# A change to a kernel

A Trainium2 kernel in Tile for eight cores. Each change is traced through the code before it is run; then its result is given, and at the end why.

## The kernel

This version passes the check below.

~~~python
import numpy as np
import ml_dtypes
from concourse import mybir
import concourse.bass as bass
A = mybir.AluOpType
F = mybir.ActivationFunctionType
X = mybir.AxisListType
bf = mybir.dt.bfloat16
f32 = mybir.dt.float32
f32r = mybir.dt.float32r
f16 = mybir.dt.float16
ALL = ("core_a", "core_b", "hbm")
G8 = [list(range(8))]
def input_shard_spec():
    return {
        "L0_attn_hidden_states": (ALL, None, None),
        "L0_c": (ALL, None),
        "L0_ffn_w_gate": (ALL, None, None),
        "L0_ffn_w_up": (ALL, None, None),
        "L0_ffn_w_down": (ALL, None, None),
    }
def _consts():
    half = 32
    inv = (1.0 / np.float32(150000.0) ** (np.arange(half, dtype=np.float32) * np.float32(2.0) / np.float32(64))).astype(np.float32)
    t = np.arange(256, dtype=np.float32)
    fr = (t[:, None] * inv[None, :]).astype(np.float32)
    cos = np.tile(np.cos(fr).T.astype(np.float32), (4, 1))
    sin = np.tile(np.sin(fr).T.astype(np.float32), (4, 1))
    rope = np.concatenate([cos, sin], 1).astype(np.float32)
    idf = np.eye(128, dtype=np.float32)
    tri = (np.arange(128)[:, None] < np.arange(128)[None, :]).astype(np.float32)
    iota = np.repeat(np.arange(48, dtype=np.float32), 8)[None, :].repeat(128, 0)
    cb = np.concatenate([tri, np.ones((128, 128), np.float32), idf, iota], 1).astype(ml_dtypes.bfloat16)
    slot = np.arange(384)
    rep = np.zeros((4, 32, 2, 3, 128), np.float32)
    for r in range(2):
        for t in range(3):
            rep[:, 8 * r + slot[128 * t:128 * t + 128] // 48, r, t, np.arange(128)] = 1
    rep = rep.reshape(128, -1).astype(ml_dtypes.bfloat16)
    srow = (slot % 48).reshape(3, 128).T.astype(np.float32)
    m = np.zeros((8, 8), np.float32)
    for r in range(8):
        m[r, :r] = 1.0 / 128
    msk = np.tile(m.reshape(1, 64), (128, 1))
    cf = np.concatenate([idf, srow, -srow, msk], 1).astype(np.float32)
    return rope, cb, rep, cf
def kernel(tc, ins, outs):
    nc = tc.nc
    out = outs[0]
    ins = {k: v[tuple(slice(None) for _ in v.shape)] for k, v in ins.items()}
    rope_n, cb_n, rep_n, cf_n = _consts()
    rope_d = nc.inline_tensor(rope_n, name="c_rope")
    cb_d = nc.inline_tensor(cb_n, name="c_bf")
    rep_d = nc.inline_tensor(rep_n, name="c_rep")
    cf_d = nc.inline_tensor(cf_n, name="c_f")
    V, S, P, T = nc.vector, nc.scalar, nc.gpsimd, nc.tensor
    with tc.sbuf_pool(name="w", bufs=1) as wp, tc.sbuf_pool(name="act", bufs=1) as ap:
        def load(name, shape, src, dt=bf, eng=None):
            t = wp.tile(shape, dt, name=name)
            (eng or nc.sync).dma_start(out=t[:], in_=src)
            return t
        wmod = ins["L0_wmod"].rearrange("(k p) n -> p k n", p=128)
        cT = load("cT", [128, 2], ins["L0_c"][0].rearrange("(k p) -> p k", p=128), eng=nc.scalar)
        xs = load("xs", [128, 2, 256], ins["L0_attn_hidden_states"][0].rearrange("(t p) m -> p t m", p=128))
        brow = wp.tile([1, 3584], bf, name="brow")
        bqv = ins["L0_attn_bq"].rearrange("(b j t) d -> b t j d", b=2, j=4)
        wm = wp.tile([128, 2, 1536], bf, name="wm")
        nc.sync.dma_start(out=wm[:, :, 0:512], in_=wmod[:, :, 0:512])
        cf = load("cf", [128, 198], cf_d[:, :], f32)
        for b in range(2):
            nc.gpsimd.dma_start(out=brow[:, 1024 * b:1024 * b + 1024].rearrange("o (t j d) -> o t j d", t=4, j=4), in_=bqv[b].unsqueeze(0))
        nc.gpsimd.dma_start(out=brow[:, 2048:2560], in_=ins["L0_attn_bk"].rearrange("h d -> (h d)").unsqueeze(0))
        wk = load("wk", [128, 2, 512], ins["L0_attn_Wk"].rearrange("(k p) h d -> p k (h d)", p=128))
        rope = load("rope", [128, 2, 256], rope_d[:, :].rearrange("p (a t) -> p a t", a=2), f32)
        wq = wp.tile([128, 2, 2, 4, 256], bf, name="wq")
        wqs = ins["L0_attn_Wq"].rearrange("(k p) (b j t) d -> p k b t j d", p=128, b=2, j=4)
        def loadq(b, t):
            for k in range(2):
                nc.sync.dma_start(out=wq[:, k, b, t].rearrange("p (j d) -> p j d", j=4), in_=wqs[:, k, b, t])
        loadq(0, 0)
        wv = load("wv", [128, 2, 512], ins["L0_attn_Wv"].rearrange("(k p) h d -> p k (h d)", p=128))
        nc.sync.dma_start(out=brow[:, 2560:3072], in_=ins["L0_attn_bv"].rearrange("h d -> (h d)").unsqueeze(0))
        loadq(0, 1)
        sink = load("sink", [128, 32], ins["L0_attn_sinks"].unsqueeze(0).to_broadcast([128, 32]))
        loadq(0, 2)
        for i in range(2):
            nc.sync.dma_start(out=brow[:, 3072 + 256 * i:3328 + 256 * i], in_=ins["L0_attn_bo"].unsqueeze(0))
        loadq(0, 3)
        for t in range(4):
            loadq(1, t)
        wo = load("wo", [128, 16, 256], ins["L0_attn_Wo"].rearrange("(c a) d m -> (a d) c m", a=2))
        nc.sync.dma_start(out=wm[:, :, 512:1536], in_=wmod[:, :, 512:1536])
        cb = load("cb", [128, 768], cb_d[:, :])
        gw = load("gw", [128, 2, 64], ins["L0_ffn_gate_w"].rearrange("(k p) e -> p k e", p=128))
        ebias = load("ebias", [128, 64], ins["L0_ffn_bias"].unsqueeze(0).to_broadcast([128, 64]))
        wsg = load("wsg", [128, 2, 96], ins["L0_ffn_ws_gate"].rearrange("(k p) f -> p k f", p=128))
        wsu = load("wsu", [128, 2, 96], ins["L0_ffn_ws_up"].rearrange("(k p) f -> p k f", p=128))
        wsd = load("wsd", [96, 256], ins["L0_ffn_ws_down"][:, :])
        rep = load("rep", [128, 6, 128], rep_d[:, :].rearrange("e (k r) -> e k r", k=6))
        weg = load("weg", [128, 8, 2, 96], ins["L0_ffn_w_gate"].rearrange("e (k p) f -> p e k f", p=128))
        weu = load("weu", [128, 8, 2, 96], ins["L0_ffn_w_up"].rearrange("e (k p) f -> p e k f", p=128))
        wed = load("wed", [96, 8, 256], ins["L0_ffn_w_down"].rearrange("e f m -> f e m"))
        idf = cf[:, 0:128]
        srow = cf[:, 128:131]
        nsrow = cf[:, 131:134]
        tri = cb[:, 0:128]
        ones_b = cb[:, 128:256]
        idb = cb[:, 256:384]
        iota48 = cb[:, 384:768].rearrange("p (s e) -> p s e", e=8)
        h2all = ap.tile([128, 8, 512], bf, name="h2all")
        posall = ap.tile([128, 8, 24], bf, name="posall")
        totall = ap.tile([128, 8, 64], bf, name="totall")
        yall = [ap.tile([128, 8, 256], bf, name="yall%d" % i) for i in range(3)]
        outall = [ap.tile([128, 8, 256], bf, name="outall%d" % i) for i in range(2)]
        pid = nc.gpsimd.partition_id()
        with tc.collective(
            replica_groups=G8,
            shared_outs=[h2all[:], posall[:], totall[:]] + [y[:] for y in yall] + [o[:] for o in outall],
            sems=7,
        ) as cc:
            with tc.psum_pool(name="psA", bufs=1) as ps, tc.sbuf_pool(name="actA", bufs=1) as apa:
                attn_and_x1(nc, tc, ap, apa, ps, ins, dict(
                    cT=cT, xs=xs, cf=cf, wm=wm, brow=brow, wk=wk, rope=rope, wq=wq, wv=wv, sink=sink, wo=wo, idf=idf,
                    idb=idb, ones_b=ones_b, pid=pid, gw=gw, ebias=ebias), out_d := {})
            with tc.psum_pool(name="psB", bufs=1) as ps, tc.sbuf_pool(name="actB", bufs=1, reuse_waits="tile") as apb:
                moe(nc, tc, apb, ps, cc, out, dict(
                    out_d, idf=idf, idb=idb, tri=tri, cb=cb, ones_b=ones_b, iota48=iota48, srow=srow, nsrow=nsrow, xs=xs,
                    wsg=wsg, wsu=wsu, wsd=wsd, rep=rep, weg=weg, weu=weu, wed=wed, h2all=h2all,
                    posall=posall, totall=totall, yall=yall, outall=outall))
def attn_and_x1(nc, tc, gp, ap, ps, ins, c, res):
    order = {mybir.EngineType.PE, mybir.EngineType.Activation, mybir.EngineType.DVE, mybir.EngineType.Pool}
    with tc.manual_schedule(engines=order):
        part2 = _attn(nc, tc, gp, ap, ps, ins, c, res)
    safe_attention(nc, tc, ap, ps, c, res["fb"], res)
    with tc.manual_schedule(engines=order):
        part2()
def safe_attention(nc, tc, ap, ps, c, a, res):
    V, S, P, T = nc.vector, nc.scalar, nc.gpsimd, nc.tensor
    idh, o, vaug, one1, brow, oT = a["idh"], a["o"], a["vaug"], a["one1"], a["brow"], a["oT"]
    nbad = nc.values_load(a["bad"][0:1, 0:1], min_val=0, max_val=8192)
    with tc.If(nbad != 0):
        msk = ap.tile([128, 2, 256], f32, name="fb_msk")
        P.memset(msk[:], 0.0)
        P.affine_select(msk[:, 0], msk[:, 0], pattern=[[-1, 256]], compare_op=A.is_ge, fill=-1e30, base=128, channel_multiplier=1)
        P.affine_select(msk[:, 1], msk[:, 1], pattern=[[1, 256]], compare_op=A.is_ge, fill=-1e30, base=0, channel_multiplier=-1)
        sinkf = ap.tile([128, 32], f32, name="fb_sink")
        V.tensor_copy(sinkf[:], c["sink"][:])
        with tc.For_i(0, 2) as b:
            with tc.For_i(0, 4) as t:
                bs, ts_ = bass.ds(b, 1), bass.ds(t, 1)
                st = {}
                for nm, idx in (("qrh", bass.ds(b * 4 + t, 1)), ("qrl", bass.ds(b * 4 + t, 1)), ("krh", bs), ("krl", bs)):
                    st[nm] = ap.tile([128, 2, 256], f16, tag="fb_" + nm, bufs=1, name="fb_" + nm)
                    V.tensor_copy(st[nm][:].rearrange("p w k -> p (w k)"), a[nm][:, idx].rearrange("p a w k -> p (a w k)"))
                for j in range(4):
                    r = slice(32 * j, 32 * j + 32)
                    sq = ps.tile([128, 2, 256], f32, tag="pj", bufs=2, name="fb_s")
                    for qt in range(2):
                        n = 0
                        for qx, kx in ((st["qrh"], st["krh"]), (st["qrl"], st["krh"]), (st["qrh"], st["krl"])):
                            for w in range(2):
                                T.matmul(sq[:, qt], qx[r, w, qt * 128:qt * 128 + 128], kx[r, w, :], start=n == 0, stop=n == 5)
                                n += 1
                    sm = ap.tile([128, 2, 256], f32, tag="fb_sm", bufs=1, name="fb_sm")
                    V.scalar_tensor_tensor(sm[:], sq[:], 0.125, msk[:], A.mult, A.add)
                    sk = ap.tile([128, 1], f32, tag="fb_sk", bufs=1, name="fb_sk")
                    V.tensor_copy(sk[:], sinkf[:, bass.ds(b * 16 + t + 4 * j, 1)])
                    mx = ap.tile([128, 2], f32, tag="fb_mx", bufs=1, name="fb_mx")
                    V.tensor_reduce(mx[:], sm[:], X.X, A.max)
                    V.tensor_scalar(mx[:], mx[:], sk[:], -1.0, A.max, A.mult)
                    den = ap.tile([128, 2], f32, tag="fb_den", bufs=1, name="fb_den")
                    se = ap.tile([128, 2], f32, tag="fb_se", bufs=1, name="fb_se")
                    for qt in range(2):
                        S.activation(sm[:, qt], sm[:, qt], F.Exp, bias=mx[:, qt:qt + 1])
                        S.activation(se[:, qt:qt + 1], sk[:], F.Exp, bias=mx[:, qt:qt + 1])
                    V.tensor_reduce(den[:], sm[:], X.X, A.add)
                    V.tensor_tensor(den[:], den[:], se[:], A.add)
                    V.reciprocal(den[:], den[:])
                    pn = ap.tile([128, 2, 256], f16, tag="fb_p", bufs=1, name="fb_p")
                    V.tensor_tensor(pn[:], sm[:], den[:].unsqueeze(2).to_broadcast([128, 2, 256]), A.mult)
                    pt = ps.tile([128, 2, 2, 128], f16, tag="av", bufs=1, name="fb_pt")
                    for kt in range(2):
                        for qt in range(2):
                            T.transpose(pt[:, kt, qt], pn[:, qt, kt * 128:kt * 128 + 128], idh[:])
                    pT = ap.tile([128, 2, 2, 128], f16, tag="fb_pT", bufs=1, name="fb_pT")
                    S.activation(pT[:], pt[:], F.Copy)
                    av = ps.tile([128, 2, 64], f32, tag="pj", bufs=2, name="fb_av")
                    for qt in range(2):
                        for kt in range(2):
                            T.matmul(av[:, qt], pT[:, kt, qt], vaug[:, kt, bass.ds(b * 4 + j, 1), 0:64].rearrange("p a b -> p (a b)"), start=kt == 0, stop=kt == 1)
                    V.tensor_copy(o[:, :, bs, j, ts_, :].rearrange("p a b c d -> p a (b c d)"), av[:])
        T.matmul(a["acc"][:], one1[:, 0:128], brow[:, 3072:3584], start=True, stop=False, skip_group_check=True)
        with tc.For_i(0, 2) as b:
            for t in (0, 2):
                po = ps.tile([128, 4, 2, 128], f16, tag="pj", bufs=2, name="fb_po")
                for j in range(4):
                    for qt in range(2):
                        T.transpose(po[:, j, qt], o[:, qt, bass.ds(b, 1), j, t:t + 2, :].rearrange("p c a d -> p (c a d)"), idh[:])
                for j in range(4):
                    S.activation(oT[:, bass.ds(b * 8 + 2 * j + t // 2, 1), :].rearrange("p a k -> p (a k)"), po[:, j].rearrange("p q k -> p (q k)"), F.Copy)
                for j in range(4):
                    ch = bass.ds(b * 8 + 2 * j + t // 2, 1)
                    for qt in range(2):
                        T.matmul(a["acc"][:, qt * 256:(qt + 1) * 256], oT[:, ch, qt * 128:(qt + 1) * 128].rearrange("p a k -> p (a k)"),
                                 c["wo"][:, ch].rearrange("p a k -> p (a k)"), start=False, stop=False, skip_group_check=True)
def _attn(nc, tc, gp, ap, ps, ins, c, res):
    V, S, P, T = nc.vector, nc.scalar, nc.gpsimd, nc.tensor
    idf = c["idf"]
    def pj(name, shape=(128, 512), dt=f32):
        return ps.tile(list(shape), dt, tag="pj", bufs=2, name=name)
    mhalf = gp.tile([128, 2], f32, name="mhalf")
    mrow = gp.tile([128, 8], f32, name="mrow")
    mmat = gp.tile([128, 8, 128], bf, name="mmat")
    hidz = gp.tile([96, 10, 128], bf, name="hidz")
    off = gp.tile([128, 8, 8], f32, name="off")
    onec = gp.tile([128, 1], f32, name="onec")
    gwf = gp.tile([128, 2, 64], f32, name="gwf")
    ebias2 = gp.tile([128, 64], f32, name="ebias2")
    modc2 = gp.tile([128, 4], f32, name="modc2")
    P.memset(mhalf[:], -0.5)
    one1 = ap.tile([1, 256], bf, name="one1")
    V.memset(one1[:], 1.0)
    wrm = ap.tile([128, 512], bf, name="wrm")
    V.memset(wrm[:], 0.0)
    wrs = ap.tile([128, 1], f32, name="wrs")
    V.memset(wrs[:], 0.0)
    S.activation(wrs[:], wrs[:], F.Exp)
    pw0 = ps.tile([128, 512], f32, tag="av", bufs=1, name="pw0")
    def warm(k, n=512):
        for _ in range(k):
            T.matmul(pw0[:, 0:n], wrm[:, 0:128], wrm[:, 0:n], start=True, stop=True)
    warm(8)
    vaug = ap.tile([128, 2, 8, 66], f16, name="vaug")
    P.memset(vaug[:, :, :, 64:66], 1.0)
    xs = c["xs"]
    st = ap.tile([128, 2, 6], f32, name="st")
    mv = ap.tile([128, 2, 2], f32, name="mv")
    ve = ap.tile([128, 2], f32, name="ve")
    rs = ap.tile([128, 2], f32, name="rs")
    xn = ap.tile([128, 2, 256], f32, name="xn")
    th = ap.tile([128, 2], f32, name="th")
    S.activation(th[:], c["cT"][:], F.Tanh, scale=0.5)
    sil = ap.tile([128, 2], f32, name="sil")
    silh = ap.tile([128, 2, 2], f16, name="silh")
    V.bn_stats(st[:, 0], xs[:, 0])
    V.scalar_tensor_tensor(sil[:], th[:], 1.0, c["cT"][:], A.add, A.mult)
    V.tensor_scalar(silh[:, :, 0], sil[:], 0.5, None, A.mult)
    V.scalar_tensor_tensor(silh[:, :, 1], sil[:], 0.5, silh[:, :, 0], A.mult, A.subtract)
    V.bn_stats(st[:, 1], xs[:, 1])
    for t in range(2):
        V.bn_aggr(mv[:, t], st[:, t])
    V.tensor_scalar(ve[:], mv[:, :, 1], 1e-5, None, A.add)
    P.tensor_tensor(rs[:], ve[:], mhalf[:], A.pow)
    pm = pj("pm")
    for i in range(4):
        n = 0
        for k in range(2):
            for hl in range(2):
                T.matmul(pm[:, i:i + 1], c["wm"][:, k, i * 128:(i + 1) * 128], silh[:, k, hl:hl + 1], start=n == 0, stop=n == 3)
                n += 1
    modc = ap.tile([128, 4], f32, name="modc")
    V.tensor_copy(modc[:, 0:2], pm[:, 0:2])
    V.tensor_scalar(modc[:, 2:4], pm[:, 2:4], 1.0, None, A.add)
    brow = c["brow"]
    pb = ps.tile([128, 512], f32, tag="acc", bufs=1, name="pb")
    for i in range(20):
        b, r = (i // 8, i % 8) if i < 16 else ((i - 16) // 2, (i - 16) % 2)
        base = (b * 1024 + (r // 2) * 256 + r % 2) if i < 16 else (2048 + 256 * b + r)
        T.matmul(pb[:, i:1 + i], brow[:, base:base + 256 - r % 2:2], one1[:, 0:1], start=True, stop=True)
    warm(1)
    bcol = ap.tile([128, 20], f32, name="bcol")
    for t in range(2):
        V.tensor_scalar(xn[:, t], xs[:, t], mv[:, t, 0:1], rs[:, t:t + 1], A.subtract, A.mult)
    hF = ap.tile([128, 2, 256], f32, name="hF")
    hh = ap.tile([128, 2, 256], f16, name="hh")
    hl = ap.tile([128, 2, 256], f16, name="hl")
    for mh in range(2):
        pt = pj("pt")
        for t in range(2):
            T.transpose(pt[:, t * 128:(t + 1) * 128], xn[:, t, mh * 128:(mh + 1) * 128], idf)
        V.tensor_scalar(hF[:, mh], pt[:, 0:256], modc[:, 2 + mh:3 + mh], modc[:, mh:mh + 1], A.mult, A.add)
        S.activation(hh[:, mh], hF[:, mh], F.Copy)
    for mh in range(2):
        V.tensor_tensor(hl[:, mh], hF[:, mh], hh[:, mh], A.subtract)
    V.tensor_copy(bcol[:], pb[:, 0:20])
    warm(2)
    sexp = ap.tile([128, 32], f32, name="sexp")
    sv = sexp[:].rearrange("p (b j t) -> p b j t", b=2, j=4)
    rope = c["rope"]
    cos, sin = rope[:, 0, :], rope[:, 1, :]
    dall = ap.tile([128, 2, 2, 4, 4], f32, name="dall")
    rall = ap.tile([128, 2, 2, 4, 4], f32, name="rall")
    o = ap.tile([128, 2, 2, 4, 4, 64], f16, name="o")
    oT = ap.tile([128, 16, 256], f16, name="oT")
    idh = ap.tile([128, 128], f16, name="idh")
    row4 = gp.tile([128, 4, 256], f32, name="row4")
    P.memset(hidz[:], 0.0)
    P.memset(off[:], 0.0)
    P.memset(onec[:], 1.0)
    P.tensor_copy(mrow[:], c["cf"][:, bass.ds(c["pid"] * 8 + 134, 8)])
    P.tensor_copy(mmat[:], mrow[:].unsqueeze(2).to_broadcast([128, 8, 128]))
    krhT, krlT = (ap.tile([128, 2, 2, 256], f16, name=n) for n in ("krh", "krl"))
    qrhT, qrlT = (ap.tile([128, 8, 2, 256], f16, name=n) for n in ("qrh", "qrl"))
    krh, krl = ([x[:, i] for i in range(2)] for x in (krhT, krlT))
    qrh, qrl = ([x[:, i] for i in range(8)] for x in (qrhT, qrlT))
    def proj(src):
        pq = pj("pq")
        for w in range(2):
            for k in range(2):
                for i, hx in enumerate((hh, hl)):
                    T.matmul(pq[:, w * 256:(w + 1) * 256], src(k)[:, w::2], hx[:, k], start=k == 0 and i == 0, stop=k == 1 and i == 1)
        return pq
    def rope_a(pq, bi):
        t1 = ap.tile([128, 2, 256], f32, tag="t1", bufs=3, name="t1")
        t2 = ap.tile([128, 2, 256], f32, tag="t2", bufs=3, name="t2")
        ev, od = pq[:, 0:256], pq[:, 256:512]
        be, bo_ = bcol[:, bi:bi + 1], bcol[:, bi + 1:bi + 2]
        V.scalar_tensor_tensor(t1[:, 0], ev, be, cos, A.add, A.mult)
        V.scalar_tensor_tensor(t2[:, 1], od, bo_, sin, A.add, A.mult)
        return t1, t2
    def rope_b(pq, bi, t1, t2):
        ev, od = pq[:, 0:256], pq[:, 256:512]
        be, bo_ = bcol[:, bi:bi + 1], bcol[:, bi + 1:bi + 2]
        V.scalar_tensor_tensor(t1[:, 1], od, bo_, cos, A.add, A.mult)
        V.scalar_tensor_tensor(t2[:, 0], ev, be, sin, A.add, A.mult)
    def rope_g(qf, t1, t2, w):
        P.tensor_tensor(qf[:, w], t1[:, w], t2[:, 1 - w], A.subtract if w == 0 else A.add)
    def split(qf, h, l):
        S.activation(h[:], qf[:], F.Copy)
        V.tensor_tensor(l[:], qf[:], h[:], A.subtract)
    def newqf():
        return ap.tile([128, 2, 256], f32, tag="qf", bufs=3, name="qf")
    def qsrc(i):
        return lambda k: c["wq"][:, k, i // 4, i % 4]
    def ksrc(b):
        return lambda k: c["wk"][:, k, 256 * b:256 * b + 256]
    def rest(pq, bi, key):
        qfs[key] = newqf()
        t1, t2 = rope_a(pq, bi)
        rope_b(pq, bi, t1, t2)
        rope_g(qfs[key], t1, t2, 0)
        rope_g(qfs[key], t1, t2, 1)
    def vproj(tt):
        pv = pj("pv")
        for k in range(2):
            T.matmul(pv[:], hh[:, k, tt * 128:(tt + 1) * 128], c["wv"][:, k], start=k == 0, stop=False)
        T.matmul(pv[:], one1[:, 0:128], brow[:, 2560:3072], start=False, stop=True)
        S.activation(vaug[:, tt, :, 0:64], pv[:].rearrange("p (g d) -> p g d", g=8), F.Copy)
    def scores(i, mid=()):
        ss = [ps.tile([128, 2, 512], f32, tag="s", bufs=2, name="s") for _ in range(2)]
        kh, kl, qh, ql = krh[i // 4], krl[i // 4], qrh[i], qrl[i]
        for kt in range(2):
            n = 0
            for kx, qx in ((kh, qh), (kl, qh), (kh, ql)):
                for w in range(2):
                    for j in range(4):
                        T.matmul(ss[j // 2][:, j % 2, kt * 256:(kt + 1) * 256], kx[32 * j:32 * j + 32, w, kt * 128:(kt + 1) * 128],
                                 qx[32 * j:32 * j + 32, w, :], start=n == 0, stop=n == 5)
                    n += 1
        ps_ = []
        for s in ss:
            p = ap.tile([128, 2, 2, 256], bf, tag="p", bufs=6, name="p")
            S.activation(p[:].rearrange("p a b c -> p (a b c)"), s[:].rearrange("p a b -> p (a b)"), F.Exp, scale=0.125)
            mask(p)
            ps_.append(p)
            if s is ss[0]:
                for f in mid:
                    f()
        return ps_
    def mask(p):
        P.affine_select(p[:, :, 0, 128:256], p[:, :, 0, 128:256], pattern=[[0, 2], [-1, 128]], compare_op=A.is_ge, fill=0.0, base=0, channel_multiplier=1)
        P.affine_select(p[:, :, 1, 0:128], p[:, :, 1, 0:128], pattern=[[0, 2], [1, 128]], compare_op=A.is_ge, fill=0.0, base=0, channel_multiplier=-1)
    def av_mm(n, p):
        b, half = n // 8, n % 2
        if half == 0:
            av = ps.tile([128, 2, 2, 65], f32, tag="av", bufs=1, name="av")
        else:
            av = pj("av1", (128, 2, 2, 65))
        for jj in range(2):
            g = 4 * b + 2 * half + jj
            for qt in range(2):
                for kt in range(2):
                    T.matmul(av[:, qt, jj, :], p[:, jj, kt, qt * 128:(qt + 1) * 128], vaug[:, kt, g, 0:65], start=kt == 0, stop=kt == 1)
        return av
    def norm(n, av):
        b, t, half = n // 8, (n // 2) % 4, n % 2
        jl = slice(2 * half, 2 * half + 2)
        V.tensor_tensor(dall[:, :, b, jl, t], av[:, :, :, 64], sv[:, b, jl, t].unsqueeze(1).to_broadcast([128, 2, 2]), A.add)
        V.reciprocal(rall[:, :, b, jl, t], dall[:, :, b, jl, t])
        V.tensor_tensor(o[:, :, b, jl, t, :], av[:, :, :, 0:64], rall[:, :, b, jl, t].unsqueeze(3).to_broadcast([128, 2, 2, 64]), A.mult)
    def trans(m, js=(0, 1, 2, 3)):
        b, t = m // 2, 2 * (m % 2)
        po = pj("po", [128, len(js), 2, 128], f16)
        for j in js:
            for qt in range(2):
                T.transpose(po[:, j - js[0], qt], o[:, qt, b, j, t:t + 2, :].rearrange("p a d -> p (a d)"), idh[:])
        c0 = 8 * b + t // 2 + 2 * js[0]
        S.activation(oT[:, c0:c0 + 2 * len(js) - 1:2, :], po[:].rearrange("p a q k -> p a (q k)"), F.Copy)
    def wo_mm(m, js=(0, 1, 2, 3)):
        b, t = m // 2, 2 * (m % 2)
        for j in js:
            ch = 8 * b + 2 * j + t // 2
            for qt in range(2):
                T.matmul(acc[:, qt * 256:(qt + 1) * 256], oT[:, ch, qt * 128:(qt + 1) * 128], c["wo"][:, ch], start=False, stop=m == 3 and j == 3, skip_group_check=True)
    def modrow(hb):
        pr = pj("pr")
        n = 0
        for k in range(2):
            for hl_ in range(2):
                T.matmul(pr[:], silb[:, k, hl_], c["wm"][:, k, 512 + hb * 512:1024 + hb * 512], start=n == 0, stop=n == 3)
                n += 1
        S.activation(row4[:, 2 * hb:2 * hb + 2], pr[:].rearrange("p (a m) -> p a m", a=2), F.Copy)
    qfs = {}
    dst = {j: (qrh[j], qrl[j]) for j in range(8)}
    dst["k"] = (krh[1], krl[1])
    def copyh(j):
        S.activation(dst[j][0], qfs[j][:], F.Copy)
    def subl(j):
        V.tensor_tensor(dst[j][1], qfs[j][:], dst[j][0], A.subtract)
    pk = proj(ksrc(0))
    pq0 = proj(qsrc(0))
    kf, qf = newqf(), newqf()
    t1, t2 = rope_a(pk, 16)
    rope_g(kf, t1, t2, 0)
    rope_b(pk, 16, t1, t2)
    rope_g(kf, t1, t2, 1)
    u1, u2 = rope_a(pq0, 0)
    rope_g(qf, u1, u2, 0)
    rope_b(pq0, 0, u1, u2)
    V.tensor_tensor(qf[:, 1], u1[:, 1], u2[:, 0], A.add)
    for w in range(2):
        S.activation(krh[0][:, w], kf[:, w], F.Copy)
    for w in (1, 0):
        S.activation(qrh[0][:, w], qf[:, w], F.Copy)
    V.tensor_tensor(krl[0], kf[:], krh[0], A.subtract)
    for w in (1, 0):
        V.tensor_tensor(qrl[0][:, w], qf[:, w], qrh[0][:, w], A.subtract)
    pq1 = proj(qsrc(1))
    vproj(0)
    rest(pq1, 2, 1)
    silb = ap.tile([128, 2, 2, 128], f16, name="silb")
    sg = ap.tile([128, 2, 256], f32, name="sg")
    gmax = ap.tile([128, 2, 256], f32, name="gmax")
    g2 = row4[:, 0:4:3]
    def prj(j):
        pq = proj(ksrc(1) if j == "k" else qsrc(j))
        rest(pq, 18 if j == "k" else 2 * j, j)
    PROJ = {0: [2], 1: [3, 4], 2: [5, "k"], 3: [6], 4: [7]}
    MID = {0: [1], 1: [2], 2: [3], 3: ["k"]}
    END = {2: [4], 3: [5], 4: [6], 5: [7]}
    SUB = {0: [1], 1: [2], 2: [3], 3: ["k"]}
    pend = {}
    for i in range(8):
        if i in (3, 5, 7):
            trans((i - 3) // 2)
        pend[i] = scores(i, [lambda j=j: copyh(j) for j in MID.get(i, [])])
        if i == 0:
            vproj(1)
            for j in SUB[0]:
                subl(j)
            prj(2)
            S.activation(sexp[:], c["sink"][:], F.Exp)
            V.tensor_copy(idh[:], idf)
            continue
        if i == 1:
            acc = ps.tile([128, 512], f32, tag="acc", bufs=1, name="acc")
            T.matmul(acc[:], one1[:, 0:128], brow[:, 3072:3584], start=True, stop=False, skip_group_check=True)
        for hlf in range(2):
            av = av_mm(2 * (i - 1) + hlf, pend[i - 1][hlf])
            norm(2 * (i - 1) + hlf, av)
        for j in SUB.get(i, []):
            subl(j)
        for j in PROJ.get(i, []):
            prj(j)
        for j in END.get(i, []):
            copyh(j)
            subl(j)
        if i in (3, 5, 7):
            wo_mm((i - 3) // 2)
        if i == 2:
            V.tensor_copy(silb[:], silh[:].unsqueeze(3).to_broadcast([128, 2, 2, 128]))
        if i == 3:
            modrow(0)
        if i == 4:
            modrow(1)
            P.tensor_scalar(row4[:, 2], row4[:, 2], 1.0, None, A.add)
        if i == 5:
            V.tensor_scalar(sg[:], g2, -0.25, None, A.min)
            V.tensor_scalar(gmax[:], g2, 0.25, None, A.max)
            V.scalar_tensor_tensor(sg[:], g2, 0.0, sg[:], A.is_lt, A.mult)
            V.scalar_tensor_tensor(gmax[:], g2, 0.0, gmax[:], A.is_ge, A.mult)
            P.tensor_tensor(g2, sg[:], gmax[:], A.add)
            P.tensor_copy(gwf[:], c["gw"][:])
            P.tensor_scalar(ebias2[:], c["ebias"][:], 2.0, None, A.mult)
            pm2 = pj("pm2")
            for i2 in range(4):
                n2 = 0
                for k in range(2):
                    for hl_ in range(2):
                        T.matmul(pm2[:, i2:i2 + 1], c["wm"][:, k, 768 + i2 * 128:768 + (i2 + 1) * 128], silh[:, k, hl_:hl_ + 1], start=n2 == 0, stop=n2 == 3)
                        n2 += 1
            V.tensor_copy(modc2[:, 0:2], pm2[:, 0:2])
            V.tensor_scalar(modc2[:, 2:4], pm2[:, 2:4], 1.0, None, A.add)
    wtile = ps.tile([128, 512], f32, tag="s", bufs=2, name="wtile")
    def warm2(n):
        for _ in range(n):
            T.matmul(wtile[:], idh[:], c["wo"][:, 0:2].rearrange("p a b -> p (a b)"), start=True, stop=True)
    av = av_mm(14, pend[7][0])
    norm(14, av)
    warm2(1)
    av = av_mm(15, pend[7][1])
    warm2(1)
    trans(3, (0, 1))
    norm(15, av)
    warm2(1)
    wo_mm(3, (0, 1))
    okd = ap.tile([128, 64], f32, name="okd")
    dflat = dall[:].rearrange("p a b j t -> p (a b j t)")
    V.tensor_scalar(okd[:], dflat, 1e30, None, A.is_le)
    V.scalar_tensor_tensor(okd[:], dflat, 1e-30, okd[:], A.is_ge, A.mult)
    okc = ap.tile([128, 1], f32, name="okc")
    V.tensor_reduce(okc[:], okd[:], X.X, A.add)
    trans(3, (2, 3))
    pbad = pj("pbad", (1, 1))
    T.matmul(pbad[:], okc[:], onec[:], start=True, stop=True)
    bad = ap.tile([1, 1], mybir.dt.int32, name="bad")
    V.tensor_scalar(bad[:], pbad[:], -1.0, 8192.0, A.mult, A.add)
    wo_mm(3, (2, 3))
    res["fb"] = dict(bad=bad, idh=idh, o=o, vaug=vaug, one1=one1, brow=brow, krh=krhT, krl=krlT, qrh=qrhT, qrl=qrlT, acc=acc, trans=trans, wo_mm=wo_mm, oT=oT)
    x1 = gp.tile([128, 2, 256], f32, name="x1")
    ga = row4[:, 0]
    st = ap.tile([128, 2, 6], f32, name="st2")
    mv = gp.tile([128, 2, 2], f32, name="mv2")
    ve = ap.tile([128, 2], f32, name="ve2")
    rs = gp.tile([128, 2], f32, name="rs2")
    def x1m(t):
        V.tensor_tensor(x1[:, t], acc[:, t * 256:(t + 1) * 256], ga, A.mult)
    def x1a(t):
        V.tensor_tensor(x1[:, t], x1[:, t], xs[:, t], A.add)
    def aggr(t):
        V.bn_aggr(mv[:, t], st[:, t])
    def vep(t):
        V.tensor_scalar(ve[:, t:t + 1], mv[:, t, 1:2], 1e-5, None, A.add)
        P.tensor_tensor(rs[:, t:t + 1], ve[:, t:t + 1], mhalf[:, 0:1], A.pow)
    def part2():
        warm2(9)
        x1m(0)
        x1a(0)
        V.bn_stats(st[:, 0], x1[:, 0])
        x1m(1)
        aggr(0)
        x1a(1)
        vep(0)
        V.bn_stats(st[:, 1], x1[:, 1])
        aggr(1)
        vep(1)
        res.update(mv=mv, rs=rs)
    res["x1"] = x1
    res["row4"] = row4
    res.update(mhalf=mhalf, mmat=mmat, hidz=hidz, off=off, onec=onec, gwf=gwf, ebias2=ebias2, modc2=modc2, acc=acc)
    return part2
def moe(nc, tc, ap, ps, cc, out, c):
    with tc.manual_schedule(engines={mybir.EngineType.PE}):
        _moe(nc, tc, ap, ps, cc, out, c)
def _moe(nc, tc, ap, ps, cc, out, c):
    V, S, P, T = nc.vector, nc.scalar, nc.gpsimd, nc.tensor
    row4, idf, idb, xs, acc = c["row4"], c["idf"], c["idb"], c["xs"], c["acc"]
    sem_h, sem_p, sem_y0, sem_y1, sem_y2, sem_o0, sem_o1 = cc.sems
    sem_y = (sem_y0, sem_y1, sem_y2)
    def bank(tag, shape, dt=f32, bufs=1, name="bk"):
        if tag in ("a", "b2"):
            tag, bufs = "a", 6
        return ps.tile(shape, dt, tag=tag, bufs=bufs, name=name)
    x1 = c["x1"]
    mv, rs = c["mv"], c["rs"]
    wt = bank("px1", [128, 384], name="wt")
    def warm(n):
        for _ in range(n):
            T.matmul(wt[:], c["ones_b"], c["cb"][:, 384:768], start=True, stop=True)
    xn = ap.tile([128, 2, 256], f32, name="xn2")
    h2 = ap.tile([128, 2, 256], f32, name="h2")
    h2b = ap.tile([128, 2, 256], bf, name="h2b")
    h2T = ap.tile([128, 2, 256], f32, name="h2T")
    h2Tb = ap.tile([128, 2, 256], bf, name="h2Tb")
    for t in range(2):
        V.tensor_scalar(xn[:, t], x1[:, t], mv[:, t, 0:1], rs[:, t:t + 1], A.subtract, A.mult)
        P.tensor_tensor(h2[:, t], xn[:, t], row4[:, 2], A.mult)
        P.tensor_tensor(h2b[:, t], h2[:, t], row4[:, 1], A.add)
    modc2 = c["modc2"]
    for t in range(2):
        pt = bank("a", [128, 2, 128], bufs=2, name="pt2")
        for mh in range(2):
            T.transpose(pt[:, mh], xn[:, t, mh * 128:(mh + 1) * 128], idf)
        S.activation(h2T[:, 0, t * 128:(t + 1) * 128], pt[:, 0], F.Identity, bias=modc2[:, 0:1], scale=modc2[:, 2:3])
        V.tensor_scalar(h2T[:, 1, t * 128:(t + 1) * 128], pt[:, 1], modc2[:, 3:4], modc2[:, 1:2], A.mult, A.add)
    warm(2)
    cc.remote_dma_broadcast_einops(c["h2all"][:], h2b[:].rearrange("p t m -> p (t m)"), remote_sem=sem_h, repeat="R p f -> S p R f")
    P.tensor_copy(h2Tb[:], h2T[:])
    pl = bank("b2", [128, 2, 64], name="pl")
    for t in range(2):
        for k in range(2):
            T.matmul(pl[:, t], h2T[:, k, t * 128:(t + 1) * 128], c["gwf"][:, k], start=k == 0, stop=k == 1)
    th = ap.tile([128, 2, 64], f32, name="thr")
    S.activation(th[:], pl[:], F.Tanh, scale=0.5)
    sb = ap.tile([128, 2, 64], f32, name="sb")
    V.tensor_tensor(sb[:], th[:], c["ebias2"][:].unsqueeze(1).to_broadcast([128, 2, 64]), A.add)
    sc = ap.tile([128, 2, 64], f32, name="sc")
    P.tensor_scalar(sc[:], th[:], 0.5, 0.5, A.mult, A.add)
    sb3 = sb[:].rearrange("p t (g i) -> p (t g) i", i=8)
    m1 = ap.tile([128, 16], f32, name="m1")
    V.tensor_reduce(m1[:], sb3, X.X, A.max)
    eq = ap.tile([128, 16, 8], f32, name="eq")
    V.tensor_tensor(eq[:], sb3, m1[:].unsqueeze(2).to_broadcast([128, 16, 8]), A.is_equal)
    V.scalar_tensor_tensor(eq[:], eq[:], -1e30, sb3, A.mult, A.add)
    gs = ap.tile([128, 16], f32, name="gs")
    V.tensor_reduce(gs[:], eq[:], X.X, A.max)
    V.tensor_tensor(gs[:], gs[:], m1[:], A.add)
    g8 = ap.tile([128, 2, 8], f32, name="g8")
    pen = ap.tile([128, 16], f32, name="pen")
    for t in range(2):
        V.max(g8[:, t], gs[:, t * 8:t * 8 + 8])
    for t in range(2):
        V.tensor_scalar(pen[:, t * 8:t * 8 + 8], gs[:, t * 8:t * 8 + 8], g8[:, t, 3:4], -1e30, A.is_lt, A.mult)
    V.tensor_tensor(eq[:], sb3, pen[:].unsqueeze(2).to_broadcast([128, 16, 8]), A.add)
    e8 = ap.tile([128, 2, 8], f32, name="e8")
    sel = ap.tile([128, 2, 64], bf, name="sel")
    eqt = eq[:].rearrange("p (t g) i -> p t (g i)", t=2)
    for t in range(2):
        V.max(e8[:, t], eqt[:, t])
    for t in range(2):
        V.tensor_scalar(sel[:, t], eqt[:, t], e8[:, t, 5:6], None, A.is_ge)
    warm(18)
    pp = bank("a", [128, 3, 64], bufs=2, name="pp")
    T.matmul(pp[:, 0], c["tri"], sel[:, 0], start=True, stop=True)
    T.matmul(pp[:, 1], c["tri"], sel[:, 1], start=True, stop=False)
    T.matmul(pp[:, 1], c["ones_b"], sel[:, 0], start=False, stop=True)
    T.matmul(pp[:, 2], c["ones_b"], sel[:, 0], start=True, stop=False)
    T.matmul(pp[:, 2], c["ones_b"], sel[:, 1], start=False, stop=True)
    uns = ap.tile([128, 2, 64], f32, name="uns")
    V.tensor_scalar(uns[:], sel[:], -300.0, 300.0, A.mult, A.add)
    msg = ap.tile([128, 8, 3, 8], bf, name="msg")
    tot = ap.tile([128, 64], bf, name="tot")
    S.activation(tot[:], pp[:, 2], F.Copy)
    V.tensor_tensor(msg[:, :, 0:2, :].rearrange("p s a e -> p a s e"), pp[:, 0:2].rearrange("p a (s e) -> p a s e", e=8),
                    uns[:].rearrange("p a (s e) -> p a s e", e=8), A.add)
    V.tensor_copy(msg[:, :, 2, :], pp[:, 2].rearrange("p (s e) -> p s e", e=8))
    cc.remote_dma_broadcast_einops(c["posall"][:], msg[:].rearrange("p s a e -> p s (a e)"), remote_sem=sem_p, rearrange="R p S f -> S p R f")
    cc.remote_dma_broadcast_einops(c["totall"][:], tot[:], remote_sem=sem_p, repeat="R p f -> S p R f")
    w = ap.tile([128, 2, 64], f32, name="w")
    P.tensor_tensor(w[:], sc[:], sel[:], A.mult)
    ws = ap.tile([128, 2], f32, name="ws")
    V.tensor_reduce(ws[:], w[:], X.X, A.add)
    V.reciprocal(ws[:], ws[:])
    pw = ap.tile([128, 2, 2, 4, 32], bf, name="pw")
    P.memset(pw[:], 0.0)
    for t in range(2):
        V.tensor_scalar(pw[:, 1, t, :, 0:16], w[:, t].rearrange("p (j e) -> p j e", j=4), ws[:, t:t + 1], 2.5, A.mult, A.mult)
    psg = bank("b2", [96, 2, 256], name="psg")
    for k in range(2):
        T.matmul(psg[:, 0], c["wsg"][:, k], h2Tb[:, k], start=k == 0, stop=k == 1)
    for k in range(2):
        T.matmul(psg[:, 1], c["wsu"][:, k], h2Tb[:, k], start=k == 0, stop=k == 1)
    warm(6)
    cc.wait_inc(sem_p, 32, acquire=[c["posall"][:], c["totall"][:]])
    pof = bank("b2", [128, 64], name="pof")
    for r in range(8):
        T.matmul(pof[:], c["mmat"][:, r], c["totall"][:, r], start=r == 0, stop=r == 7)
    ssg = ap.tile([96, 256], f32, name="ssg")
    S.activation(ssg[:], psg[:, 0], F.Tanh, scale=0.5)
    V.scalar_tensor_tensor(ssg[:], ssg[:], 1.0, psg[:, 0], A.add, A.mult)
    hs = ap.tile([96, 256], bf, name="hs")
    V.scalar_tensor_tensor(hs[:], ssg[:], 0.5, psg[:, 1], A.mult, A.mult)
    warm(4)
    pa = c["posall"][:].rearrange("p r (a e) -> p r a e", a=3)
    off, off2 = c["off"], ap.tile([128, 8, 8], f32, name="off2")
    tt = pa[:, :, 2]
    V.tensor_copy(off[:, 1], tt[:, 0])
    V.tensor_tensor(off[:, 2:8], tt[:, 1:7], tt[:, 0:6], A.add)
    V.tensor_copy(off2[:, 0:3], off[:, 0:3])
    V.tensor_tensor(off2[:, 3:8], off[:, 3:8], off[:, 1:6], A.add)
    V.tensor_tensor(off2[:, 5:8], off2[:, 5:8], off2[:, 1:4], A.add)
    pos = ap.tile([128, 8, 2, 8], bf, name="pos")
    V.tensor_tensor(pos[:], pa[:, :, 0:2], off2[:].unsqueeze(2).to_broadcast([128, 8, 2, 8]), A.add)
    msgv = msg[:, :, 0:2, :].rearrange("p s a e -> p a s e").rearrange("p a (j s2) e -> p a j s2 e", j=4)
    ppw = bank("a", [128, 2, 256], bf, bufs=2, name="ppw")
    pwT = ap.tile([128, 2, 256], bf, name="pwT")
    C = ap.tile([128, 24, 256], bf, name="C")
    srow, rep = c["srow"], c["rep"]
    kts = [(k, r) for k in range(3) for r in (0, 2, 4, 6, 1, 3, 5, 7)]
    def cmm(lo, hi):
        pcs = []
        for i in range(lo, hi):
            k, r = kts[i]
            j = r // 2
            pc = bank("a", [128, 2, 256], name="pc")
            T.matmul(pc[:].rearrange("p a b -> p (a b)"), rep[32 * j:32 * j + 32, 3 * (r % 2) + k], pwT[32 * j:32 * j + 32].rearrange("p a b -> p (a b)"), start=True, stop=True)
            pcs.append((k, r, pc))
        return pcs
    def cev(pcs, npool=0):
        for n, (k, r, pc) in enumerate(pcs):
            wc = ap.tile([128, 256], bf, tag="wc", bufs=4, name="wc")
            S.activation(wc[:], pc[:, 1], F.Copy)
            if n < npool:
                oh = ap.tile([128, 256], bf, tag="oh", bufs=3, name="oh")
                S.activation(oh[:], pc[:, 0], F.Square, bias=c["nsrow"][:, k:k + 1])
                S.activation(oh[:], oh[:], F.Relu, bias=c["onec"][:], scale=-1.0)
                P.tensor_tensor(C[:, 3 * r + k], oh[:], wc[:], A.mult)
            else:
                V.scalar_tensor_tensor(C[:, 3 * r + k], pc[:, 0], srow[:, k:k + 1], wc[:], A.is_equal, A.mult)
    cc.wait_inc(sem_h, 16, acquire=[c["h2all"][:]])
    px = [bank("px%d" % i, [128, 48, 8], name="px%d" % i) for i in range(2)]
    D = []
    def mkD(r):
        d = ap.tile([128, 2, 48, 8], bf, tag="D", bufs=8, name="D")
        for t in range(2):
            V.tensor_tensor(d[:, t], pos[:, r, t].unsqueeze(1).to_broadcast([128, 48, 8]), c["iota48"], A.is_equal)
        D.append(d)
    def disp(r):
        for t in range(2):
            for mh in range(2):
                T.matmul(px[mh][:], c["h2all"][:, r, t * 256 + mh * 128:t * 256 + (mh + 1) * 128], D[r][:, t], start=r == 0 and t == 0, stop=r == 7 and t == 1)
    for r in range(8):
        mkD(r)
        if r == 1:
            for t in range(2):
                V.tensor_tensor(pw[:, 0, t, :, 0:16].rearrange("p j (s e) -> p j s e", e=8), msgv[:, t],
                                pof[:].rearrange("p (j s e) -> p j s e", j=4, e=8), A.add)
    disp(0)
    for i in range(2):
        for t in range(2):
            T.transpose(ppw[:, i, t * 128:(t + 1) * 128], pw[:, i, t].rearrange("p j e -> p (j e)"), idb)
    S.activation(pwT[:], ppw[:], F.Copy)
    for r in range(1, 8):
        disp(r)
        if r in (3, 4, 5, 6):
            cev(cmm(2 * r - 6, 2 * r - 4), npool=r in (3, 5))
    xe = ap.tile([128, 2, 8, 48], bf, name="xe")
    V.tensor_copy(xe[:, 0], px[0][:].rearrange("p s e -> p e s"))
    S.activation(xe[:, 1], px[1][:].rearrange("p s e -> p e s"), F.Copy)
    fin = [bank("px%d" % t, [128, 256], name="fin%d" % t) for t in range(2)]
    for t in range(2):
        T.matmul(fin[t][:], hs[:, t * 128:(t + 1) * 128], c["wsd"][:], start=True, stop=False)
    hidz = c["hidz"]
    pieces = []
    for k in range(3):
        for e in range(8):
            lo, hi = max(128 * k, 48 * e), min(128 * k + 128, 48 * e + 48)
            if lo < hi:
                pieces.append((k, e, lo, hi))
    ym = [ap.tile([128, 256], bf, name="ym%d" % i) for i in range(3)]
    pgs = []
    for hf in range(2):
        pg = bank("a", [96, 2, 4, 48], name="pg")
        for e4 in range(4):
            e = hf * 4 + e4
            for i, wt_ in enumerate((c["weg"], c["weu"])):
                for k in range(2):
                    T.matmul(pg[:, i, e4], wt_[:, e, k], xe[:, k, e], start=k == 0, stop=k == 1)
        pgs.append(pg)
    def gate(hf):
        pg = pgs[hf]
        sgt = ap.tile([96, 4, 48], f32, tag="sgt", bufs=2, name="sgt")
        S.activation(sgt[:], pg[:, 0], F.Tanh, scale=0.5)
        V.scalar_tensor_tensor(sgt[:], sgt[:], 1.0, pg[:, 0], A.add, A.mult)
        for n, (k, e, lo, hi) in enumerate(pieces):
            if e // 4 == hf:
                V.scalar_tensor_tensor(hidz[:, n, lo - 128 * k:hi - 128 * k], sgt[:, e % 4, lo - 48 * e:hi - 48 * e], 0.5,
                                       pg[:, 1, e % 4, lo - 48 * e:hi - 48 * e], A.mult, A.mult)
    def ydown(k):
        py = bank("a", [128, 256], name="py")
        mine = [(n, e) for n, (k2, e, lo, hi) in enumerate(pieces) if k2 == k]
        for q, (n, e) in enumerate(mine):
            T.matmul(py[:], hidz[:, n], c["wed"][:, e], start=q == 0, stop=q == len(mine) - 1)
        if k == 1:
            V.tensor_copy(ym[k][:], py[:])
        else:
            S.activation(ym[k][:], py[:], F.Copy)
        cc.remote_dma_broadcast_einops(c["yall"][k][:], ym[k][:], remote_sem=sem_y[k], repeat="R p f -> S p R f")
    def comb(k):
        cc.wait_inc(sem_y[k], 16, acquire=[c["yall"][k][:]])
        for t in range(2):
            for r in range(8):
                T.matmul(fin[t][:], C[:, 3 * r + k, t * 128:(t + 1) * 128], c["yall"][k][:, r], start=False, stop=k == 2 and r == 7)
    gate(0)
    pc2 = cmm(8, 10)
    ydown(0)
    gate(1)
    cev(pc2)
    ydown(1)
    ydown(2)
    cev(cmm(10, 12))
    cev(cmm(12, 16), npool=1)
    cev(cmm(16, 20), npool=1)
    comb(0)
    cev(cmm(20, 24), npool=1)
    comb(1)
    comb(2)
    ob = [ap.tile([128, 256], bf, name="ob%d" % t) for t in range(2)]
    of = ap.tile([128, 2, 256], f32, name="of")
    for t in range(2):
        V.tensor_tensor(of[:, t], fin[t][:], row4[:, 3], A.mult)
        V.tensor_tensor(ob[t][:], of[:, t], x1[:, t], A.add)
        cc.remote_dma_broadcast_einops(c["outall"][t][:], ob[t][:], remote_sem=(sem_o0, sem_o1)[t], repeat="R p f -> S p R f")
    for t in range(2):
        cc.wait_inc((sem_o0, sem_o1)[t], 16, acquire=[c["outall"][t][:]])
        nc.sync.dma_start(out=out[:, t * 128:(t + 1) * 128, :].rearrange("r p m -> p r m"), in_=c["outall"][t][:])
~~~

## The check

Each version is built for the chip and then run in the instruction-level simulator with its race detector on. The run must end, and the outputs must be finite and agree with the reference within bounds. A version can fail by a data race, a semaphore race, a deadlock, NaN or inf, wrong values, a read of memory that it has not written, or a refusal by the build. The simulator fills memory that was never written with NaN and refuses most reads of bytes that still belong to an earlier tile. Tile gives a tile its slot at its first write; tiles of one tag take their slots in the order in which the code first writes them, while other ready work may be reordered; a deadlock over slots is found when the kernel is built.

## Change 1, to the kernel above

~~~diff
--- before.py
+++ after.py
@@ -32,17 +32,20 @@
     iota = np.repeat(np.arange(48, dtype=np.float32), 8)[None, :].repeat(128, 0)
     cb = np.concatenate([tri, np.ones((128, 128), np.float32), idf, iota], 1).astype(ml_dtypes.bfloat16)
     slot = np.arange(384)
-    rep = np.zeros((4, 32, 2, 3, 128), np.float32)
+    e, cs = slot // 48, slot % 48 - 24
+    rep = np.zeros((2, 64, 2, 3, 128), np.float32)
     for r in range(2):
         for t in range(3):
-            rep[:, 8 * r + slot[128 * t:128 * t + 128] // 48, r, t, np.arange(128)] = 1
-    rep = rep.reshape(128, -1).astype(ml_dtypes.bfloat16)
-    srow = (slot % 48).reshape(3, 128).T.astype(np.float32)
+            q = slice(128 * t, 128 * t + 128)
+            for row, v in ((0, 0 * cs + 1), (16, 6 * cs), (32, 0 * cs - 3)):
+                rep[:, row + 8 * r + e[q], r, t, np.arange(128)] = v[q]
+    rep = rep.reshape(128, -1).astype(np.float16)
+    bcol = (-3 * cs * cs).reshape(3, 128).T.astype(np.float32)
     m = np.zeros((8, 8), np.float32)
     for r in range(8):
         m[r, :r] = 1.0 / 128
     msk = np.tile(m.reshape(1, 64), (128, 1))
-    cf = np.concatenate([idf, srow, -srow, msk], 1).astype(np.float32)
+    cf = np.concatenate([idf, bcol, 0 * bcol, msk], 1).astype(np.float32)
     return rope, cb, rep, cf
 def kernel(tc, ins, outs):
     nc = tc.nc
@@ -96,13 +99,12 @@
         wsg = load("wsg", [128, 2, 96], ins["L0_ffn_ws_gate"].rearrange("(k p) f -> p k f", p=128))
         wsu = load("wsu", [128, 2, 96], ins["L0_ffn_ws_up"].rearrange("(k p) f -> p k f", p=128))
         wsd = load("wsd", [96, 256], ins["L0_ffn_ws_down"][:, :])
-        rep = load("rep", [128, 6, 128], rep_d[:, :].rearrange("e (k r) -> e k r", k=6))
+        rep = load("rep", [128, 6, 128], rep_d[:, :].rearrange("e (k r) -> e k r", k=6), dt=f16)
         weg = load("weg", [128, 8, 2, 96], ins["L0_ffn_w_gate"].rearrange("e (k p) f -> p e k f", p=128))
         weu = load("weu", [128, 8, 2, 96], ins["L0_ffn_w_up"].rearrange("e (k p) f -> p e k f", p=128))
         wed = load("wed", [96, 8, 256], ins["L0_ffn_w_down"].rearrange("e f m -> f e m"))
         idf = cf[:, 0:128]
-        srow = cf[:, 128:131]
-        nsrow = cf[:, 131:134]
+        bcol = cf[:, 128:131]
         tri = cb[:, 0:128]
         ones_b = cb[:, 128:256]
         idb = cb[:, 256:384]
@@ -124,7 +126,7 @@
                     idb=idb, ones_b=ones_b, pid=pid, gw=gw, ebias=ebias), out_d := {})
             with tc.psum_pool(name="psB", bufs=1) as ps, tc.sbuf_pool(name="actB", bufs=1, reuse_waits="tile") as apb:
                 moe(nc, tc, apb, ps, cc, out, dict(
-                    out_d, idf=idf, idb=idb, tri=tri, cb=cb, ones_b=ones_b, iota48=iota48, srow=srow, nsrow=nsrow, xs=xs,
+                    out_d, idf=idf, idb=idb, tri=tri, cb=cb, ones_b=ones_b, iota48=iota48, bcol=bcol, xs=xs,
                     wsg=wsg, wsu=wsu, wsd=wsd, rep=rep, weg=weg, weu=weu, wed=wed, h2all=h2all,
                     posall=posall, totall=totall, yall=yall, outall=outall))
 def attn_and_x1(nc, tc, gp, ap, ps, ins, c, res):
@@ -292,7 +294,7 @@
     rall = ap.tile([128, 2, 2, 4, 4], f32, name="rall")
     o = ap.tile([128, 2, 2, 4, 4, 64], f16, name="o")
     oT = ap.tile([128, 16, 256], f16, name="oT")
-    idh = ap.tile([128, 128], f16, name="idh")
+    idh = gp.tile([128, 128], f16, name="idh")
     row4 = gp.tile([128, 4, 256], f32, name="row4")
     P.memset(hidz[:], 0.0)
     P.memset(off[:], 0.0)
@@ -651,10 +653,10 @@
     ws = ap.tile([128, 2], f32, name="ws")
     V.tensor_reduce(ws[:], w[:], X.X, A.add)
     V.reciprocal(ws[:], ws[:])
-    pw = ap.tile([128, 2, 2, 4, 32], bf, name="pw")
+    pw = ap.tile([128, 2, 4, 64], f16, name="pw")
     P.memset(pw[:], 0.0)
     for t in range(2):
-        V.tensor_scalar(pw[:, 1, t, :, 0:16], w[:, t].rearrange("p (j e) -> p j e", j=4), ws[:, t:t + 1], 2.5, A.mult, A.mult)
+        V.tensor_scalar(pw[:, t, :, 0:16], w[:, t].rearrange("p (j e) -> p j e", j=4), ws[:, t:t + 1], 2.5, A.mult, A.mult)
     psg = bank("b2", [96, 2, 256], name="psg")
     for k in range(2):
         T.matmul(psg[:, 0], c["wsg"][:, k], h2Tb[:, k], start=k == 0, stop=k == 1)
@@ -681,32 +683,22 @@
     V.tensor_tensor(off2[:, 5:8], off2[:, 5:8], off2[:, 1:4], A.add)
     pos = ap.tile([128, 8, 2, 8], bf, name="pos")
     V.tensor_tensor(pos[:], pa[:, :, 0:2], off2[:].unsqueeze(2).to_broadcast([128, 8, 2, 8]), A.add)
-    msgv = msg[:, :, 0:2, :].rearrange("p s a e -> p a s e").rearrange("p a (j s2) e -> p a j s2 e", j=4)
-    ppw = bank("a", [128, 2, 256], bf, bufs=2, name="ppw")
-    pwT = ap.tile([128, 2, 256], bf, name="pwT")
-    C = ap.tile([128, 24, 256], bf, name="C")
-    srow, rep = c["srow"], c["rep"]
-    kts = [(k, r) for k in range(3) for r in (0, 2, 4, 6, 1, 3, 5, 7)]
-    def cmm(lo, hi):
-        pcs = []
-        for i in range(lo, hi):
-            k, r = kts[i]
-            j = r // 2
-            pc = bank("a", [128, 2, 256], name="pc")
-            T.matmul(pc[:].rearrange("p a b -> p (a b)"), rep[32 * j:32 * j + 32, 3 * (r % 2) + k], pwT[32 * j:32 * j + 32].rearrange("p a b -> p (a b)"), start=True, stop=True)
-            pcs.append((k, r, pc))
-        return pcs
-    def cev(pcs, npool=0):
-        for n, (k, r, pc) in enumerate(pcs):
-            wc = ap.tile([128, 256], bf, tag="wc", bufs=4, name="wc")
-            S.activation(wc[:], pc[:, 1], F.Copy)
-            if n < npool:
-                oh = ap.tile([128, 256], bf, tag="oh", bufs=3, name="oh")
-                S.activation(oh[:], pc[:, 0], F.Square, bias=c["nsrow"][:, k:k + 1])
-                S.activation(oh[:], oh[:], F.Relu, bias=c["onec"][:], scale=-1.0)
-                P.tensor_tensor(C[:, 3 * r + k], oh[:], wc[:], A.mult)
+    ptmp = ap.tile([128, 2, 64], f32, name="ptmp")
+    ppw = bank("a", [128, 2, 256], f16, name="ppw")
+    pwT = ap.tile([128, 2, 256], f16, name="pwT")
+    C = ap.tile([128, 3, 2, 2, 2, 256], f16, name="C")
+    bcol, rep, idh = c["bcol"], c["rep"], c["fb"]["idh"]
+    def cgroup(g, eng=(0, 1)):
+        k, par = g // 2, g % 2
+        pcs = [bank("a", [128, 2, 256], name="pc") for _ in range(2)]
+        for hb in range(2):
+            for half in range(2):
+                T.matmul(pcs[half][:, hb], rep[64 * half:64 * half + 64, 3 * par + k], pwT[64 * half:64 * half + 64, hb], start=True, stop=True)
+        for half in range(2):
+            if eng[half]:
+                V.tensor_scalar(C[:, k, par, half], pcs[half][:], bcol[:, k:k + 1], 0.0, A.add, A.max)
             else:
-                V.scalar_tensor_tensor(C[:, 3 * r + k], pc[:, 0], srow[:, k:k + 1], wc[:], A.is_equal, A.mult)
+                S.activation(C[:, k, par, half], pcs[half][:], F.Relu, bias=bcol[:, k:k + 1])
     cc.wait_inc(sem_h, 16, acquire=[c["h2all"][:]])
     px = [bank("px%d" % i, [128, 48, 8], name="px%d" % i) for i in range(2)]
     D = []
@@ -722,24 +714,26 @@
     for r in range(8):
         mkD(r)
         if r == 1:
-            for t in range(2):
-                V.tensor_tensor(pw[:, 0, t, :, 0:16].rearrange("p j (s e) -> p j s e", e=8), msgv[:, t],
-                                pof[:].rearrange("p (j s e) -> p j s e", j=4, e=8), A.add)
-    disp(0)
-    for i in range(2):
-        for t in range(2):
-            T.transpose(ppw[:, i, t * 128:(t + 1) * 128], pw[:, i, t].rearrange("p j e -> p (j e)"), idb)
-    S.activation(pwT[:], ppw[:], F.Copy)
-    for r in range(1, 8):
+            V.tensor_tensor(ptmp[:].rearrange("p a (s e) -> p a s e", e=8), msg[:, :, 0:2, :].rearrange("p s a e -> p a s e"),
+                            pof[:].rearrange("p (s e) -> p s e", e=8).unsqueeze(1).to_broadcast([128, 2, 8, 8]), A.add)
+            P.tensor_scalar(pw[:, :, :, 16:32], ptmp[:].rearrange("p t (j e) -> p t j e", j=4), 64.0, -24.0, A.min, A.add)
+            P.tensor_tensor(pw[:, :, :, 32:48], pw[:, :, :, 16:32], pw[:, :, :, 16:32], A.mult)
+    for r in range(8):
         disp(r)
-        if r in (3, 4, 5, 6):
-            cev(cmm(2 * r - 6, 2 * r - 4), npool=r in (3, 5))
+        if r == 2:
+            for hb in range(2):
+                for t in range(2):
+                    T.transpose(ppw[:, hb, t * 128:(t + 1) * 128], pw[:, t, 2 * hb:2 * hb + 2].rearrange("p j e -> p (j e)"), idh[:])
+            S.activation(pwT[:], ppw[:], F.Copy)
+        if r == 5:
+            cgroup(0)
     xe = ap.tile([128, 2, 8, 48], bf, name="xe")
     V.tensor_copy(xe[:, 0], px[0][:].rearrange("p s e -> p e s"))
     S.activation(xe[:, 1], px[1][:].rearrange("p s e -> p e s"), F.Copy)
     fin = [bank("px%d" % t, [128, 256], name="fin%d" % t) for t in range(2)]
     for t in range(2):
         T.matmul(fin[t][:], hs[:, t * 128:(t + 1) * 128], c["wsd"][:], start=True, stop=False)
+    cgroup(1)
     hidz = c["hidz"]
     pieces = []
     for k in range(3):
@@ -780,21 +774,18 @@
         cc.wait_inc(sem_y[k], 16, acquire=[c["yall"][k][:]])
         for t in range(2):
             for r in range(8):
-                T.matmul(fin[t][:], C[:, 3 * r + k, t * 128:(t + 1) * 128], c["yall"][k][:, r], start=False, stop=k == 2 and r == 7)
+                T.matmul(fin[t][:], C[:, k, r % 2, r // 2 % 2, r // 4, t * 128:(t + 1) * 128], c["yall"][k][:, r], start=False, stop=k == 2 and r == 7)
     gate(0)
-    pc2 = cmm(8, 10)
+    cgroup(2, (0, 0))
     ydown(0)
     gate(1)
-    cev(pc2)
+    cgroup(3)
     ydown(1)
     ydown(2)
-    cev(cmm(10, 12))
-    cev(cmm(12, 16), npool=1)
-    cev(cmm(16, 20), npool=1)
-    comb(0)
-    cev(cmm(20, 24), npool=1)
-    comb(1)
-    comb(2)
+    cgroup(4)
+    cgroup(5)
+    for k in range(3):
+        comb(k)
     ob = [ap.tile([128, 256], bf, name="ob%d" % t) for t in range(2)]
     of = ap.tile([128, 2, 256], f32, name="of")
     for t in range(2):
~~~

### Trace

1. The diff in order.
 - `_consts`: `rep` is rebuilt as (2,64,2,3,128) in f16. `srow`/`-srow` become `bcol` and zeros in `cf` columns 128:134.
 - `kernel`: `rep` is loaded as f16. `bcol` replaces `srow`/`nsrow` as a view and in the dict.
 - `_attn`: `idh` moves from pool `actA` to pool `act`.
 - `_moe`: `pw` becomes [128,2,4,64] f16. `ptmp` is added. `ppw`, `pwT` and `C` become f16.
 - `cmm`/`cev` and the tags `wc`/`oh` go. `cgroup` takes two tag-`a` banks per call.
 - The dispatch loop, the C index in `comb` and the tail order change. No semaphore count changes.

2. Constants. In `rep[:, row + 8 * r + e[q], r, t, np.arange(128)] = v[q]` the advanced indices sit side by side after one slice, so the target is (2,128) and `v[q]` of 128 broadcasts. With `e` in 0..7 and r in 0..1, the rows are 0..15 (value 1), 16..31 (6·cs) and 32..47 (-3). Rows 48..63 stay 0. The reshape gives 768 columns, block index 3·r+t, matching `rep[..., 3 * par + k]`. The largest magnitude is 144, exact in f16. `cf` keeps 128+3+3+64 = 198 columns, so `c["pid"] * 8 + 134` still finds the mask.

3. Does the arithmetic reproduce the one-hot times weight? With p' = p-24, the matmul yields w + 6·cs·p' - 3·p'². The bias adds -3·cs², giving w - 3(p'-cs)². On a match this is w; off a match by integers it is at most w-3. `ws[:, t:t + 1], 2.5` normalizes the weights to a sum of 2.5, so w-3 ≤ -0.5 and the Relu or max gives 0.

4. What of unselected experts and positions past 47? `uns` adds 300 where `sel` is 0, and `64.0, -24.0, A.min, A.add` caps p' at 40. cs ends at 23, so p' = 40 is 17 or more away. Positions 48..63 give p' ≥ 24, still at least 1 away. Squares reach 1600, below 2048, hence exact in f16. The terms reach about 3456, where fp32 spacing is near 2.4e-4; that is a small absolute error on w, and w itself keeps more bits in f16 than it had in bf16. Values are sound.

5. Layout of `pw`. Expert 16j+x lies at `pw[:, t, j, x]`, from `w[:, t].rearrange("p (j e) -> p j e", j=4)`. `ptmp` is (s e) = 64 wide, split with j=4, so it agrees. The transpose takes `pw[:, t, 2 * hb:2 * hb + 2]`, 128 contiguous columns, so output partition 64·half+x belongs to j = 2hb+half. Shard r = 2j+par = 4hb+2half+par. `cgroup` writes `C[:, k, par, half]` with hb inside; `comb` reads `C[:, k, r % 2, r // 2 % 2, r // 4, ...]`. For r=0: (0,0,0). For r=3: par 1, half 1, hb 0. For r=6: par 0, half 1, hb 1. For r=7: (1,1,1). All match, and k=0..2 × par=0..1 is covered by g=0..5, each called once.

6. Are all bytes of `pw` written before the transposes? `P.memset(pw[:], 0.0)` covers 64 columns, V writes 0:16, and Pool writes 16:32 then 32:48; 48:64 stay zero. The second Pool operation reads what the first wrote on the same partitions, and Tile tracks that dependency. `ptmp` is written whole (2×8×8 = 128 elements) before Pool reads it.

7. Operand legality. The `ptmp` add has one PSUM input (`pof`) and one SBUF input (`msg`), within VectorE's limit of one PSUM tensor that the Trainium skill's PSUM page gives. Its three free dims are the form already used to write `msg`. Pool touches only `ptmp` and `pw`, both in SBUF. `ppw` is an f16 transpose of f16 input with an f16 identity, like `fb_pt`. Its four 128-wide unit-step runs start on 4-byte boundaries, so the two-slot transpose writes land in place. The 64-row matmuls start at partition 0 or 64. The f16 `C` against bf16 `yall` is a mixed pair; `c["wm"]` (bf16) against `silh` (f16) has that pairing in reverse, and `idh` against `c["wo"]` has exactly this one.

8. Row tiles and banks. Half 0 writes only `pcs[0]` and half 1 only `pcs[1]`, so within one `cgroup` call different row tiles do not share a bank. Within a bank, hb=0 and hb=1 use separate 256-column ranges, each a single `start=True, stop=True` matmul; clearing the bits harms no open sum. The open `px` groups sit in the `px0`/`px1` banks, away from tag `a`.

9. Can the six `a` slots deadlock? First writes in order: pt, pt, pl, pp, psg, pof (1-6), ppw (7), pc 8-9, pc 10-11, pg 12-13, pc 14-15, py 16, pc 17-18, py 19-20, pc 21-24. It is enough for each that the tile six earlier and those before it are released.
 - For 7 that is pt0, read by S and V long before.
 - For 11 it is psg, read by the `ssg`/`hs` operations.
 - For 12 it is pof, read by the `ptmp` add; for 13 it is ppw, read into `pwT` after r=2.
 - For 14-15 it is group 0, evacuated after r=5.
 - For 18 it is pg0, drained by `gate(0)`; for 19 it is pg1, drained by `gate(1)`, written before `ydown(1)`.
 - For 24 it is 18, drained in `cgroup(3)`.
 No listed reader waits for a later PE instruction, so there is no cycle.

10. PE order at r=2: the transposes wait for V's `ptmp` add, then Pool, but V's `mkD` operations need no PE result from the loop (`D` has 8 buffers for 8 tiles). `pof` was finished before the loop. PE waits and continues.

11. `idh` lifetime. `c["fb"]["idh"]` comes through `dict(out_d, ...)`, filled by `res["fb"]` before `moe` runs. It is written by `V.tensor_copy(idh[:], idf)` at i=0. Left in `actA`, it would have been overlaid by `actB`; `gp.tile` places it in `act`, which stays open. The other names: `nsrow`, `srow`, `cmm` and `cev` have no remaining readers.

12. Removed code and waits. `cev` carried no explicit wait. The three `comb` calls still each begin with `cc.wait_inc(sem_y[k], 16, ...)` after the matching `ydown`. Space: `C` and `pw` keep their sizes (12288 and 1024 bytes), 3584 bytes of `wc`/`oh` go, and 512+256 arrive; the total falls.

13. PSUM access: in `cgroup`, S reads `pcs[0]` and V reads `pcs[1]`, separate banks, and with `(0, 0)` S reads both in order. Tile's tracking covers reuse by PE.

14. Weighing: no fault found. The riskiest new access is PE's read of `idh` in the second phase, closed by `idh = gp.tile(...)`; next is the C index order, closed in step 5. The forecast is a pass, with small residual doubt over Pool's f16 operations.

Verdict before the run: it passes the check (chance of passing: 88 in 100).

### Result

The version passed the check.

## Why change 1 passed

A near version deadlocked:

~~~text
concourse.bass_interp.DeadlockException: Deadlock detected!
Core 0, ins I-1630, BassTilePoolBoundary (release boundary of pool actA) from kernel.py::123 deadlocked waiting for instruction I-1826, InstMatmult from kernel.py::726 to complete in instruction I-1630
Core 0, ins I-1630, BassTilePoolBoundary (release boundary of pool actA) from kernel.py::123 deadlocked waiting for instruction I-1827, InstMatmult from kernel.py::726 to complete in instruction I-1630
Core 0, ins I-1630, BassTilePoolBoundary (release boundary of pool actA) from kernel.py::123 deadlocked waiting for instruction I-2110, BassTileRelease from test.py::544 to start in instruction I-1630
[cut]
~~~

From that version to this one:

~~~diff
--- before.py
+++ after.py
@@ -295,5 +295,5 @@
     o = ap.tile([128, 2, 2, 4, 4, 64], f16, name="o")
     oT = ap.tile([128, 16, 256], f16, name="oT")
-    idh = ap.tile([128, 128], f16, name="idh")
+    idh = gp.tile([128, 128], f16, name="idh")
     row4 = gp.tile([128, 4, 256], f32, name="row4")
     P.memset(hidz[:], 0.0)
~~~

The easiest place to break was the identity of the new f16 transposes. In `_moe`, `T.transpose(ppw[:, hb, t * 128:(t + 1) * 128], ... idh[:])` reads a tile made in `_attn`, after the `with` that holds `actA` has closed. `idh = gp.tile([128, 128], f16, name="idh")` takes it from pool `act`, which stays open around `moe`. `_moe` reads no other `actA` tile, so the boundary has nothing late to wait for.

The near version differs only in `ap.tile`. Its message says the release boundary of pool actA waits for I-1826 and I-1827, both InstMatmult, and for the start of I-2110, a BassTileRelease. Counted from the header of the hunk that adds it, line 726 is the `T.transpose(ppw[...` line, so those matmuls are the transposes that read `idh`; I-2110 is likely its release. The transposes read `pw`, an `actB` tile, and actB follows actA; that is the likely closing side of the cycle, since the rest of the message is cut. What the message shows is that the boundary of a pool waits for instructions that still read its tiles.

The arithmetic also holds: w - 3(p'-cs)² is w on a match and at most -0.5 otherwise, which the Relu or max turns to 0.

On a chip. No chip run of this version is shown, and a pass in the simulator leaves that open.

The trace in hindsight. The forecast was right. Step 11 decided it: `idh` lies in `act`, written at i=0 before its later read. One of its clauses is false: "it would have been overlaid by `actB`". The near run deadlocked at the actA boundary instead, which waits for readers, so no overlay occurred.

Step 4's "The terms reach about 3456" is true only on a match (6·24·24). With cs = -24 and p' = 40 the term is 5760 in magnitude, but the Relu or max gives 0 there, so the conclusion stands.

Recounted and sound: 24 tag-`a` tiles over six slots, 12288 and 1024 bytes, 3584 against 768 bytes. The pass settles for the simulator the mixed f16 and bf16 matmuls and Pool's f16 operations.

To carry over. When a change makes a later phase read a tile of an earlier phase, check that the tile's pool stays open past that read; in this kernel a pool that closed first gave a deadlock at its release boundary.
